# A change to a kernel

A Trainium2 kernel in raw Bass. Each change is traced through the code before it is run; then its result is given, and at the end why.

## The inputs

The reference program's inputs, by name, type and shape:

~~~text
L0_attn_inputs_embeds: float32 [8, 256, 128]
L0_attn_Wqkv: float32 [12, 384, 128]
L0_attn_bqkv: float32 [12, 384]
L0_attn_Wproj: float32 [12, 128, 128]
L0_attn_bproj: float32 [12, 128]
L0_ffn_q_w: float32 [128, 128]
L0_ffn_k_w: float32 [128, 128]
L0_ffn_v_w: float32 [128, 128]
L0_ffn_out_w: float32 [128, 128]
L0_ffn_gate_w: float32 [128, 128]
L0_ffn_gate_b: float32 [128]
L0_ffn_scale_w: float32 [16, 8]
L0_ffn_n1_g: float32 [128]
L0_ffn_n1_b: float32 [128]
L0_ffn_n2_g: float32 [128]
L0_ffn_n2_b: float32 [128]
L0_ffn_moe_gate_w: float32 [128, 8]
L0_ffn_moe_gate_b: float32 [8]
L0_ffn_w1: float32 [8, 128, 256]
L0_ffn_b1: float32 [8, 256]
L0_ffn_ln_g: float32 [8, 256]
L0_ffn_ln_b: float32 [8, 256]
L0_ffn_w2: float32 [8, 256, 128]
L0_ffn_b2: float32 [8, 128]
L0_ffn_res_scale: float32 [8]
~~~

## The kernel

This version passes the check below. Parts that the changes do not touch are left out, as marked.

~~~python
import numpy as np
import concourse.bass as bass
from concourse import mybir
from concourse.alu_op_type import AluOpType as ALU
from contextlib import ExitStack
fp32 = mybir.dt.float32
bf16 = mybir.dt.bfloat16
u32 = mybir.dt.uint32
ACT = mybir.ActivationFunctionType
AX = mybir.AxisListType
P = 128
B, T, C = 8, 256, 128
TT = T // P
NT = B * TT
L = 12
# ... lines 16 to 19 left out
GB = 4
Q4 = 4
QW = P // Q4
# ... lines 23 to 27 left out
CBQ, CBP, CKT, CVT, CQT, CPT, CQN = 0, 1, 2, 2 + C, 2 + 2 * C, 2 + 3 * C, 2 + 4 * C
CQB = CQN + C
WCOLS = CQB
BQ = C + B
def build(nc, x_d, lw_d, lb_d, fw, consts, out_d):
    ctx = ExitStack()
    with ctx:
# ... lines 35 to 38 left out
        X = sb("X", [P, B, TT, C])
        XT = sb("XT", [P, B, T])
        IR = sb("IR", [P, B, C])
        BR = sb("BR", [B, 2, 2 * C])
        KV = sb("KV", [P, 2 * C])
        MEAN = sb("MEAN", [P, B])
        MEAN0 = sb("MEAN0", [P, B])
        MSUM = sb("MSUM", [P, B])
        IDN = sb("IDN", [P, P])
        MASK = sb("MASK", [P, Q4, QW])
        DIAG = sb("DIAG", [B, B])
# ... lines 50 to 57 left out
        G = piece(B * C, B, C)
        RT = piece(B * C, B, C)
        IA = piece(2 * B * C, 2, B, C)
        U = piece(B * C, B, C)
        GV = piece(B * C, B, C)
        MF = piece(B * C, B, C)
        BT = piece(B * BQ, B, BQ)
        V8 = piece(B * C, B, C)
        WL = piece(2 * (WCOLS + B), 2, WCOLS + B)
# ... lines 67 to 73 left out
        OTS = sb("OTS", [P, 3, Q4, T])
        VT = sb("VT", [P, NT + TT, H, HD])
        VS = sb("VS", [P, NSLOT, TT, H, QW])
# ... lines 77 to 156 left out
        def bank(g, k):
            return PS[:, 4 * g + k, :]
        def batches(ap):
            return ap.rearrange("p (b c) -> p b c", b=GB)
        s_const = sem("const_loaded")
        s_x = [sem(f"x_loaded_{u}") for u in range(2)]
        s_w = [sem(f"layer_weights_loaded_{u}") for u in range(2)]
# ... lines 164 to 170 left out
        s_g = sem("gram_ready")
        s_mean = sem("mean_ready")
        s_p = sem("gv_done")
        s_pc = sem("gv_copied")
        s_row = sem("mean_keys_values_done")
        s_kv = sem("mean_keys_values_copied")
        s_v8 = sem("mean_values_spread")
        s_qbd = sem("mean_queries_done")
        s_qb = sem("mean_queries_ready")
        s_k = sem("ktv_done")
        s_m = sem("ktv_masked")
        s_r = sem("rt_done")
        s_rt = sem("rt_ready")
        s_b = sem("bt_done")
        s_bt = sem("bt_copied")
        s_a = sem("a_done")
        s_ia = sem("ia_ready")
        s_ym = sem("mean_update_done")
        s_u = sem("u_done")
        s_uc = sem("u_copied")
        s_gd = sem("gram_done")
# ... lines 192 to 291 left out
        def tile_experts(engine, first, n):
            return nc.values_load_multi_w_load_instructions(
                TEXPI[0:1, bass.ds(first, n)], engines=(engine,), min_val=0, max_val=E - 2,
# ... lines 295 to 299 left out
        cols = lambda i: slice(4 * P * i, 4 * P * (i + 1))
        flat = lambda ap: ap.rearrange("p a c -> p (a c)")
        XTF = XT[:].rearrange("p b t -> p (b t)")
        SROW = 3 * QW
        KEXP, KMAX = SROW + 3, 2 * QW + HD
        @block.sync
        def _(sp):
# ... lines 307 to 309 left out
            sp.dma_start(IDN[:], consts["ident"]).then_inc(s_const, 16)
            sp.dma_start(MASK[:], consts["mask"]).then_inc(s_const, 16)
            sp.dma_start(DIAG[:], consts["diag"]).then_inc(s_const, 16)
            sp.dma_start(B1F, fw["b1"].broadcast_to([3, E * F])).then_inc(s_eb, 16)
            sp.dma_start(ALF[:], consts["alf"]).then_inc(s_eb, 16)
            sp.dma_start(B2F, fw["b2"].broadcast_to([3, E * C])).then_inc(s_eb, 16)
            for u in range(2):
                sp.dma_start(WL[:, u, 0:WCOLS], lw_d[u]).then_inc(s_w[u], 16)
                sp.dma_start(BR[:, u, :], lb_d[u:u + 1, :].broadcast_to([B, 2 * C])).then_inc(s_w[u], 16)
            sp.wait_ge(s_vsz, 1)
            sp.dma_start(xs_d.rearrange("(p n) c -> p (n c)", p=P), VS[:].rearrange("p a b c d -> p (a b c d)")[:, 0:NS * C]).then_inc(s_zf, 16)
            for n in range(2):
                sp.dma_start(scr[n, :, :, :, B * T:].rearrange("h s d t -> (h s d) t").rearrange("(p r) t -> p r t", r=3),
                             VS[:].rearrange("p a b c d -> p (a b c d)").bitcast(bf16)[:, 0:3 * T].rearrange("p (r t) -> p r t", r=3)).then_inc(s_zf, 16)
            with sp.Fori(0, L // 2 - 1) as i:
                for u in range(2):
                    sp.wait_ge(s_mean, 2 * i + u + 2)
                    sp.dma_start(WL[:, u, 0:WCOLS], lw_d[bass.ds(2 * i + u + 2, 1)].rearrange("l p c -> p (l c)")).then_inc(s_w[u], 16)
                    sp.dma_start(BR[:, u, :], lb_d[bass.ds(2 * i + u + 2, 1), :].broadcast_to([B, 2 * C])).then_inc(s_w[u], 16)
# ... lines 329 to 333 left out
            sp.dma_start(ROWS[:], fw["rows"].broadcast_to([P, 4 * C]).rearrange("p (r c) -> p r c", r=4)).then_inc(s_we, 16)
            sp.dma_start(ER[:], fw["er"].broadcast_to([P, 3 * E]).rearrange("p (r c) -> p r c", r=3)).then_inc(s_we, 16)
# ... lines 336 to 339 left out
            def store_parts(half):
                sp.wait_ge(s_q3, (1, 4)[half])
                sp.wait_ge(s_k3, (1, 4)[half])
                t = (slice(0, 2 * T), slice(2 * T, B * T))[half]
# ... lines 344 to 359 left out
            def store_shift(n, slot, half):
                heads = slice(half * H // 2, (half + 1) * H // 2)
                sp.wait_ge(s_shd, 2 * n + half + 1)
                sp.dma_start(scm[slot, :, heads, :].rearrange("s h (q t) -> (h q) s t", q=TT), SH[:, half]).then_inc(s_shs[half], 16)
            def load_shift(n, slot, half):
                heads = slice(half * H // 2, (half + 1) * H // 2)
# ... lines 366 to 390 left out
            with sp.Fori(0, 2) as i:
# ... lines 392 to 396 left out
            sp.dma_start(SC_, consts["slots"].broadcast_to([P, E * NT + E * E + NX])).then_inc(s_sc, 16)
# ... lines 398 to 407 left out
            with sp.Fori(0, (NPAIR - 5) // 2) as i:
# ... lines 409 to 419 left out
        def _(pool):
            nc.gpsimd.memset(VS[:], 0.0).then_inc(s_vsz, 1)
            nc.gpsimd.memset(KV[:], 0.0).then_inc(s_zero, 1)
            nc.gpsimd.memset(V8[:], 0.0).then_inc(s_zero, 1)
            pool.wait_ge(s_const, 64)
            nc.gpsimd.tensor_copy(RT[:], IDN[:].unsqueeze(1).broadcast_to([P, B, C])).then_inc(s_zero, 1)
            nc.gpsimd.tensor_copy(IA[:, 1], IDN[:].unsqueeze(1).broadcast_to([P, B, C])).then_inc(s_zero, 1)
# ... lines 427 to 432 left out
            for full, parts in ((B1F, B1P), (B2F, B2P)):
                for r in range(3):
                    nc.gpsimd.tensor_copy(parts[0:3], full).then_inc(s_zb, 1)
                    done += 1
                    if r < 2:
                        pool.wait_ge(s_zb, done)
                        nc.gpsimd.tensor_scalar(TAKE[:, 0:full.shape[1]], parts[0:3], ALF[:, r:r + 1], None, ALU.mult).then_inc(s_zb, 1)
                        pool.wait_ge(s_zb, done + 1)
                        nc.gpsimd.tensor_tensor(full, full, TAKE[:, 0:full.shape[1]], ALU.add).then_inc(s_zb, 1)
# ... lines 442 to 451 left out
            def rstd(i):
                t = slice(4 * i, 4 * i + 4)
                pool.wait_ge(s_mv, i + 1)
                nc.gpsimd.tensor_scalar(VE[:, t], MV[:, t, 1], EPS, None, ALU.add).then_inc(s_ve, 1)
                pool.wait_ge(s_ve, i + 1)
                nc.gpsimd.tensor_tensor(RS[:, t], VE[:, t], NH[:, t], ALU.pow).then_inc(s_rs, 1)
            for i in range(4):
                rstd(i)
                if i % 2:
                    t = slice(4 * i, 4 * i + 4)
                    pool.wait_ge(s_rs, i + 1)
                    nc.gpsimd.tensor_tensor(VE[:, t], MV[:, t, 0], RS[:, t], ALU.mult).then_inc(s_nb0, 1)
                    pool.wait_ge(s_nb0, i // 2 + 1)
                    nc.gpsimd.tensor_scalar(NB[:, t], VE[:, t], -1.0, None, ALU.mult).then_inc(s_nb, 1)
# ... lines 466 to 473 left out
            def shift_parts(n, half, first=False):
                m = 2 * n + half
                pool.wait_ge(s_shb, m + 1)
                if not first:
# ... lines 478 to 498 left out
            with pool.Fori(0, 2) as i:
                for u in range(3):
                    pool_step(i, 1 + u)
            for i in range(4):
                pool.wait_ge(s_shd, 16)
                t = slice(4 * i, 4 * i + 4)
                pool.wait_ge(s_mv, i + 5)
                nc.gpsimd.tensor_scalar(VE[:, t], MV[:, t, 1], EPS, None, ALU.add).then_inc(s_ve, 1)
                pool.wait_ge(s_ve, i + 5)
                nc.gpsimd.tensor_tensor(RS[:, t], VE[:, t], NH[:, t], ALU.pow).then_inc(s_rs, 1)
            nc.gpsimd.tensor_tensor(XN, XN, ROWS[:, 3, :].unsqueeze(1).broadcast_to([P, NT, C]), ALU.add).then_inc(s_xb, 1)
# ... lines 510 to 512 left out
            def hidden_rstd(m, u):
                alone(pool, s_mv2, m + 1)
                nc.gpsimd.tensor_scalar(VE2[:, u], MV2[:, u, :, 1], EPS, None, ALU.add).then_inc(s_ve2, 1)
                alone(pool, s_ve2, m + 1)
                nc.gpsimd.tensor_tensor(RS2[:, u], VE2[:, u], NH[:, 0:2], ALU.pow).then_inc(s_rs2, 1)
            with pool.Fori(0, NPAIR // 2) as i:
# ... lines 519 to 524 left out
            def late_rstd(k):
                part, i = FINAL[k]
                t = slice(4 * i, 4 * i + 4)
                pool.wait_ge(s_mv, 8 + k + 1)
                nc.gpsimd.tensor_scalar(VE[:, t], MV[:, t, 1], EPS, None, ALU.add).then_inc(s_ve, 1)
                pool.wait_ge(s_ve, 8 + k + 1)
                nc.gpsimd.tensor_tensor(RS[:, t], VE[:, t], NH[:, t], ALU.pow).then_inc(s_rs, 1)
                if part == "block":
                    pool.wait_ge(s_rs, 8 + k + 1)
                    nc.gpsimd.tensor_tensor(VE[:, t], MV[:, t, 0], RS[:, t], ALU.mult).then_inc(s_nb0, 1)
                    pool.wait_ge(s_nb0, 2 + i + 1)
                    nc.gpsimd.tensor_scalar(NB[:, t], VE[:, t], -1.0, None, ALU.mult).then_inc(s_nb, 1)
            for u in range(2):
                pool.wait_ge(s_ys[u], 16 + 16 * ((NPAIR + 1 - u) // 2))
            gather(0)
            gather(1)
            late_rstd(0)
            gather(2)
            late_rstd(1)
            gather(3)
            for k in range(2, 8):
                late_rstd(k)
        @block.tensor
        def _(pe):
            mm = nc.tensor.matmul
            pe.wait_ge(s_const, 64)
            for g in range(2):
                pe.wait_ge(s_x[g], 32)
                for t in range(TT):
                    last = mm(batches(bank(g, 0)), AVG[:], X[:, GB * g:GB * (g + 1), t, :], start=t == 0, stop=t == TT - 1)
                last.then_inc(s_mrow, 1)
                for b in range(GB):
                    for t in range(TT):
                        last = mm(bank(g, 1)[:, b:b + 1], X[:, GB * g + b, t, :], AVG[:, 0:1], start=t == 0, stop=t == TT - 1)
                last.then_inc(s_mcol, 1)
            for g in range(2):
                pe.wait_ge(s_xc, 2 * g + 2)
                for b in range(GB):
                    xb = X[:, GB * g + b]
                    for t in range(TT):
                        last = mm(bank(g, 2)[:, b * C:(b + 1) * C], xb[:, t, :], xb[:, t, :], start=t == 0, stop=t == TT - 1)
                last.then_inc(s_gram, 1)
            for i, (g, k) in enumerate(((0, 3), (1, 3), (0, 0), (1, 0))):
                for j in range(2 * TT):
                    last = nc.tensor.transpose(bank(g, k)[:, j * P:(j + 1) * P], X[:, 2 * i + j // TT, j % TT, :], IDN[:])
                last.then_inc(s_xct, 1)
            pe.wait_ge(s_xt, 4)
            pe.wait_ge(s_zero, 5)
            def rt_product(l, u, g):
                if g == 0:
# ... lines 575 to 637 stand in the diff
                last.then_inc(s_r, 1)
            pe.wait_ge(s_ir, 2)
            for i in range(4):
                for b in (2 * i, 2 * i + 1):
                    last = mm(PS[:, i, (b % 2) * T:(b % 2 + 1) * T], IR[:, b, :], XT[:, b, :], start=True, stop=True)
                last.then_inc(s_h, 1)
            for i in range(4):
                pe.wait_ge((s_htv, s_hta)[i % 2], i // 2 + 1)
                for k in range(4):
                    last = nc.tensor.transpose(PS[:, 4 + i, k * P:(k + 1) * P], HT[:, 4 * i + k, :], IDN[:])
                last.then_inc(s_tok, 1)
            def turn_x1(i):
                pe.wait_ge(s_x1[i % 2], i // 2 + 1)
                for k in range(4):
                    last = nc.tensor.transpose(PS[:, i, k * P:(k + 1) * P], XN[:, 4 * i + k, :], IDN[:])
                last.then_inc(s_x1t, 1)
            turn_x1(0)
            turn_x1(1)
            pe.wait_ge(s_wf, 16 * 7)
            def project(w, bank_, i, done):
                pe.wait_ge(s_xtc, i + 1)
                mm(PS[:, bank_ + i, :], QW_[w][:], XTF[:, cols(i)], start=True, stop=True).then_inc(done, 1)
            queries = lambda i: project("qw", 4, i, s_q)
            keys = lambda i: project("kw", 0, i, s_kd)
            def query_scale(i):
                pe.wait_ge(s_qf, i + 1)
                mm(PS[:, 4 + i, :], SWB[:], flat(QF)[:, cols(i)], start=True, stop=True).then_inc(s_z, 1)
            queries(0)
            keys(0)
            turn_x1(2)
            queries(1)
            turn_x1(3)
            pe.wait_ge(s_swb, 1)
            query_scale(0)
            keys(1)
            query_scale(1)
            queries(2)
            keys(2)
            queries(3)
            query_scale(2)
            keys(3)
            query_scale(3)
            for i in range(4):
                pe.wait_ge(s_kf, i + 1)
                for k in range(4):
                    last = mm(PS[:, i, k * P:(k + 1) * P], XTF[:, (4 * i + k) * P:(4 * i + k + 1) * P], QW_["vw"][:], start=True, stop=True)
                last.then_inc(s_v, 1)
            def max_scores(M, j, slot, loaded):
# ... lines 686 to 688 left out
                for k in range(4):
                    h = 4 * (j // 2) + k
                    last = mm(PS[:, 2 * (j % 2) + k // 2, (k % 2) * T:(k % 2 + 1) * T],
                              QS[0:KMAX, slot, h, (j % 2) * P:(j % 2 + 1) * P], KS[0:KMAX, slot, h, :], start=True, stop=True)
                last.then_inc(s_mxd, 1)
            def shift_rows(n, half, slot):
                pe.wait_ge(s_max, 8 * n + 4 * half + 4)
                nm = NM[:, slot, half * H // 2:(half + 1) * H // 2, :].rearrange("p h q -> p (h q)")
                nc.tensor.transpose(PS[0:H, 7, 0:P], nm, IDN[:]).then_inc(s_mt, 1)
            def pv(b, j, slot, first):
# ... lines 699 to 701 left out
                if j % 2 == 0 and not (first and j == 0):
                    pe.wait_ge(s_ot, 4 * b + j // 2)
                for k in range(4):
                    last = mm(PS[QW * k:QW * (k + 1), 6, 0:T], VS[:, slot, j % 2, 4 * (j // 2) + k, :],
                              PT[:, (2 * j + k // 2) % 4, k % 2, :], start=j % 2 == 0, stop=j % 2 == 1)
                last.then_inc(s_pv, 1)
            def out_tokens(b, qt, slot):
                pe.wait_ge(s_ot, 4 * b + 4)
                for g in range(Q4):
                    last = nc.tensor.transpose(PS[:, 7, g * P:(g + 1) * P], OTS[:, slot, g, qt * P:(qt + 1) * P], IDN[:])
# ... lines 712 to 721 left out
            def outputs_turned(i):
                pe.wait_ge(s_max, 66)
                pe.wait_ge(s_on, 4 * i + 4)
                for k in range(4):
                    last = nc.tensor.transpose(PS[:, i, k * P:(k + 1) * P], ON[:, 4 * i + k, :], IDN[:])
                last.then_inc(s_ott, 1)
            def gate(i):
                pe.wait_ge(s_otc, i + 1)
                mm(PS[:, i, :], QW_["gw"][:], flat(OT)[:, cols(i)], start=True, stop=True).then_inc(s_gt, 1)
            def out_projection(i):
                pe.wait_ge(s_og, i + 1)
                for k in range(4):
                    last = mm(PS[:, i, k * P:(k + 1) * P], OT[:, 4 * i + k, :], QW_["ow"][:], start=True, stop=True)
                last.then_inc(s_at, 1)
            def x2_turned(i):
                pe.wait_ge(s_x2, i + 1)
                for k in range(4):
                    last = nc.tensor.transpose(PS[:, i, k * P:(k + 1) * P], X2[:, 4 * i + k, :], IDN[:])
                last.then_inc(s_x2t, 1)
            def logits(i):
                pe.wait_ge(s_x2c, i + 1)
                for n in range(4 * i, 4 * i + 4):
                    last = mm(PS[:, 5, n * E:(n + 1) * E], X2T[:, n * P:(n + 1) * P], MG[:], start=True, stop=True)
                last.then_inc(s_lg, 1)
            def pe_step(i, c, first=False, last=False, beside={}):
                b, r = NSLOT * i + c, c % NSLOT
                for j in range(8):
# ... lines 749 to 753 left out
                    for k in (0, 1):
                        if not (first and j == 0):
                            pe.wait_ge(s_exp, 16 * b + 2 * j + k - 1)
                        for hh in (0, 1):
                            h = 4 * (j // 2) + 2 * k + hh
                            o = mm(PS[:, 4 + k, hh * T:(hh + 1) * T], KS[0:KEXP, r, h, (j % 2) * P:(j % 2 + 1) * P],
                                   QS[0:KEXP, r, h, :], start=True, stop=True)
                        o.then_inc(s_qk, 1)
                    if j > 0:
                        pv(b, j - 1, r, first)
                    elif not first:
# ... lines 765 to 768 left out
                    if j == 3 and not first:
                        pe.wait_ge(s_shb, 16 if last else 2 * b + 3)
                        out_tokens(b - 1, 0, (c - 1) % NSLOT)
                    if j == 5 and not first:
                        pe.wait_ge(s_on, 2 * b - 1)
                        out_tokens(b - 1, 1, (c - 1) % NSLOT)
                    if j == 6 and not last:
                        if first:
# ... lines 777 to 782 left out
            pe_step(0, 0, first=True)
            with pe.Fori(0, 2) as i:
# ... lines 785 to 809 left out
            mm(rank, UNIT[:, 0], OH, start=True, stop=False)
            pe.wait_ge(s_pre, 4)
            mm(rank, UNIT[:, 1], SUMS[1][:, NT // 2 - 1:], start=False, stop=True).then_inc(s_rk, 1)
            def turn_x(h, u):
                pe.wait_ge(s_xs[u], 16 * h + 16)
                for k in range(2):
                    last = nc.tensor.transpose(PS[:, 4 + u, k * P:(k + 1) * P], XS[:, u, k], IDN[:])
                last.then_inc(s_xst, 1)
            def hidden(m, u, x):
                pe.wait_ge(s_xsc, m + 1)
                for k in range(2):
                    out = PS[:, u, k * F:(k + 1) * F]
                    mm(out, ONE3[:], B1P[:, bass.ds(x[k] * F, F)], start=True, stop=False)
                    last = mm(out, XST[:, u, k * P:(k + 1) * P], W1[:, bass.ds(x[k], 1), :].rearrange("p o f -> p (o f)"),
                              start=False, stop=True)
                last.then_inc(s_h1, 1)
            def turn_hidden(m, u):
                pe.wait_ge(s_nrm, m + 1)
                for c in range(FC):
                    for k in range(2):
                        last = nc.tensor.transpose(PS[:, 2 + u, (2 * c + k) * P:(2 * c + k + 1) * P], HN[:, u, k, c * P:(c + 1) * P], IDN[:])
                last.then_inc(s_td, 1)
            def output(m, u, x):
                pe.wait_ge(s_gl, m + 1)
                for k in range(2):
                    out = PS[:, 6 + u, k * C:(k + 1) * C]
                    mm(out, ONE3[:], B2P[:, bass.ds(x[k] * C, C)], start=True, stop=False)
                    for c in range(FC):
                        last = mm(out, GT[:, u, c, k * P:(k + 1) * P], W2[:, bass.ds(x[k], 1), c, :].rearrange("p o c -> p (o c)"),
                                  start=False, stop=c == FC - 1)
                last.then_inc(s_y, 1)
            pe.wait_ge(s_zb, 18)
            pe.wait_ge(s_te, 1)
            x = tile_experts(mybir.EngineType.PE, 0, 4)
            turn_x(0, 0)
            turn_x(0, 1)
            hidden(0, 0, x[0:2])
            turn_x(1, 0)
            hidden(1, 1, x[2:4])
            turn_hidden(0, 0)
            with pe.Fori(0, NPAIR // 2 - 1) as i:
                x = tile_experts(mybir.EngineType.PE, 4 * i, 8)
                for u in range(2):
                    m = 2 * i + u
                    turn_x(i + 1 + u, 1 - u)
                    hidden(m + 2, u, x[4 + 2 * u:6 + 2 * u])
                    turn_hidden(m + 1, 1 - u)
                    output(m, u, x[2 * u:2 * u + 2])
            m = NPAIR - 3
            x = tile_experts(mybir.EngineType.PE, 2 * m, 6)
            hidden(m + 2, 0, x[4:6])
            turn_hidden(m + 1, 1)
            output(m, 0, x[0:2])
            turn_hidden(m + 2, 0)
            output(m + 1, 1, x[2:4])
            output(m + 2, 0, x[4:6])
        @block.scalar
        def _(act):
            copy = lambda out, in_: nc.scalar.activation(out, in_, ACT.Copy)
            for i, (g, k) in enumerate(((0, 3), (1, 3), (0, 0), (1, 0))):
                act.wait_ge(s_xct, i + 1)
                copy(XT[:, 2 * i:2 * i + 2, :], bank(g, k).rearrange("p (b t) -> p b t", b=2)).then_inc(s_xt, 1)
# ... lines 872 to 892 stand in the diff
                for b in (2 * i, 2 * i + 1):
                    o = nc.scalar.activation(flat(HT)[:, b * T:(b + 1) * T], PS[:, i, (b % 2) * T:(b % 2 + 1) * T],
                                             ACT.Identity, bias=MSUM[:, b:b + 1])
                o.then_inc(s_hta, 1)
            for i in (1, 3):
                act.wait_ge(s_nb, i // 2 + 1)
                for k in range(4):
                    n = 4 * i + k
                    o = nc.scalar.activation(XN[:, n, :], PS[:, 4 + i, k * P:(k + 1) * P], ACT.Identity,
                                             scale=RS[:, n:n + 1], bias=NB[:, n:n + 1])
                o.then_inc(s_x1[1], 1)
                act.wait_ge(s_x1t, i)
                copy(XTF[:, cols(i - 1)], PS[:, i - 1, :]).then_inc(s_xtc, 1)
                act.wait_ge(s_x1t, i + 1)
                copy(XTF[:, cols(i)], PS[:, i, :]).then_inc(s_xtc, 1)
            def keys_scaled(i):
                act.wait_ge(s_kd, i + 1)
                nc.scalar.activation(flat(KF)[:, cols(i)], PS[:, i, :], ACT.Copy, scale=SCALE).then_inc(s_kf, 1)
                act.wait_ge(s_kf, i + 1)
                copy(KP[:, 0, cols(i)], flat(KF)[:, cols(i)]).then_inc(s_k1, 1)
            def tanh_scale(i):
                act.wait_ge(s_z, i + 1)
                nc.scalar.activation(flat(TH[:])[:, cols(i)], PS[:, 4 + i, :], ACT.Tanh, scale=0.5).then_inc(s_th, 1)
            def key_part_2(i):
                act.wait_ge(s_k1r, i + 1)
                copy(KP[:, 1, cols(i)], flat(KF)[:, cols(i)]).then_inc(s_k2, 1)
            def query_part_1(i):
                act.wait_ge(s_qs, i + 1)
                copy(QP[:, 0, cols(i)], flat(QF)[:, cols(i)]).then_inc(s_q1, 1)
            def query_part_2(i):
                act.wait_ge(s_q1r, i + 1)
                copy(QP[:, 1, cols(i)], flat(QF)[:, cols(i)]).then_inc(s_q2, 1)
            keys_scaled(0)
            tanh_scale(0)
            key_part_2(0)
            query_part_1(0)
            keys_scaled(1)
            query_part_2(0)
            tanh_scale(1)
            keys_scaled(2)
            for i in range(1, 4):
                key_part_2(i)
                query_part_1(i)
                if i < 3:
                    tanh_scale(i + 1)
                query_part_2(i)
# ... lines 939 to 951 left out
            def act_step(i, c, first=False, beside={}):
                b, r = NSLOT * i + c, c % NSLOT
                for j in range(8):
                    for k in (0, 1):
                        act.wait_ge(s_qk, 16 * b + 2 * j + k + 1)
                        if not (first and j < 2):
# ... lines 958 to 962 left out
                    elif j == 0 and not first:
# ... lines 964 to 966 left out
            act_step(0, 0, first=True)
            with act.Fori(0, 2) as i:
# ... lines 969 to 975 left out
                x2t_copied(i)
            act.wait_ge(s_rch, 12)
            nc.scalar.activation(R1[5][:], R1[4][:], ACT.Exp).then_inc(s_ed, 1)
            def gelu(m, u, x):
                alone(act, s_td, m + 1)
                for k in range(2):
                    for c in range(FC):
                        o = nc.scalar.activation(GT[:, u, c, k * P:(k + 1) * P], PS[:, 2 + u, (2 * c + k) * P:(2 * c + k + 1) * P], ACT.Gelu,
                                                 scale=LNW[:, 0, c, bass.ds(x[k], 1)], bias=LNW[:, 1, c, bass.ds(x[k], 1)])
                o.then_inc(s_gl, 1)
            def copy_output(h, u, m):
                act.wait_ge(s_ys[u], 16 * h + 16)
                act.wait_ge(s_y, m + 1)
                copy(YS[:, u].rearrange("p k c -> p (k c)"), PS[:, 6 + u, 0:2 * C]).then_inc(s_yc, 1)
            for u in range(2):
                nc.scalar.copy(RC[:, u, 0:1], IDN[:, 0:1]).then_inc(s_ys[u], 16)
            nc.scalar.activation(RC[:, 1, 1:2], IDN[:, 0:1], ACT.Gelu)
            act.wait_ge(s_te, 1)
            gelu(0, 0, tile_experts(mybir.EngineType.Activation, 0, 2))
            with act.Fori(0, NPAIR // 2) as i:
                x = tile_experts(mybir.EngineType.Activation, 4 * i, 8)
                for u in range(2):
                    m = 2 * i + 1 + u
                    gelu(m, 1 - u, x[2 + 2 * u:4 + 2 * u])
                    copy_output(i, u, m - 1)
            copy_output(NPAIR // 2, 0, NPAIR - 1)
            for i in range(4):
                act.wait_ge(s_nb, 2 + i + 1)
                for n in range(4 * i, 4 * i + 4):
                    o = nc.scalar.activation(ACC[:, n, :], ACC[:, n, :], ACT.Identity, scale=RS[:, n:n + 1], bias=NB[:, n:n + 1])
                o.then_inc(s_fo, 1)
        @block.vector
        def _(dve):
            tt = nc.vector.tensor_tensor
            for g in range(2):
                dve.wait_ge(s_mrow, g + 1)
                for t in range(TT):
                    xg = X[:, GB * g:GB * (g + 1), t, :]
                    if t == 0:
                        dve.wait_ge(s_mcol, g + 1)
                    tt(xg, xg, batches(bank(g, 0)), ALU.subtract).then_inc(s_xc, 1)
            for M, done in ((MEAN0, s_zero), (MEAN, s_mean)):
                for g in range(2):
                    o = nc.vector.tensor_copy(M[:, GB * g:GB * (g + 1)], bank(g, 1)[:, 0:GB])
                o.then_inc(done, 1)
            for g in range(2):
# ... lines 1022 to 1057 stand in the diff
            tt(MSUM[:], MEAN[:], MEAN0[:], ALU.add).then_inc(s_ms, 1)
            dve.wait_ge(s_ms, 1)
            for i in (0, 2):
                dve.wait_ge(s_h, i + 1)
                for b in (2 * i, 2 * i + 1):
                    o = nc.vector.tensor_scalar(flat(HT)[:, b * T:(b + 1) * T], PS[:, i, (b % 2) * T:(b % 2 + 1) * T],
                                                MSUM[:, b:b + 1], None, ALU.add)
                o.then_inc(s_htv, 1)
            dve.wait_ge(s_wf, 16 * 7)
            nc.vector.tensor_scalar(SWB[:], EM[:], SWC[:, 0:1], None, ALU.mult).then_inc(s_swb, 1)
            def statistics(src, i, k0):
                for k in range(4):
                    o = nc.vector.bn_stats(ST[:, 4 * i + k, :], src(k))
                o.then_inc(s_st, 1)
                dve.wait_ge(s_st, k0 + i + 1)
                for k in range(4):
                    o = nc.vector.bn_aggr(MV[:, 4 * i + k, :], ST[:, 4 * i + k, :])
                o.then_inc(s_mv, 1)
            for i in range(4):
                dve.wait_ge(s_tok, i + 1)
                statistics(lambda k: PS[:, 4 + i, k * P:(k + 1) * P], i, 0)
                if i in (2, 3):
                    j = 2 * i - 4
                    dve.wait_ge(s_rs, j + 1)
                    for k in range(4):
                        n = 4 * j + k
                        o = nc.vector.tensor_scalar(XN[:, n, :], PS[:, 4 + j, k * P:(k + 1) * P], MV[:, n, 0:1], RS[:, n:n + 1],
                                                    ALU.subtract, ALU.mult)
                    o.then_inc(s_x1[0], 1)
            def queries_copied(i):
                dve.wait_ge(s_q, i + 1)
                nc.vector.tensor_copy(flat(QF)[:, cols(i)], PS[:, 4 + i, :]).then_inc(s_qf, 1)
            def queries_scaled(i):
                q = flat(QF)[:, cols(i)]
                dve.wait_ge(s_th, i + 1)
                nc.vector.scalar_tensor_tensor(q, flat(TH[:])[:, cols(i)], 1.0, q, ALU.add, ALU.mult).then_inc(s_qs, 1)
            def query_rest_1(i):
                q = flat(QF)[:, cols(i)]
                dve.wait_ge(s_q1, i + 1)
                tt(q, q, QP[:, 0, cols(i)], ALU.subtract).then_inc(s_q1r, 1)
            def query_part_3(i):
                dve.wait_ge(s_q2, i + 1)
                tt(QP[:, 2, cols(i)], flat(QF)[:, cols(i)], QP[:, 1, cols(i)], ALU.subtract).then_inc(s_q3, 1)
            queries_copied(0)
            queries_copied(1)
            queries_scaled(0)
            query_rest_1(0)
# ... lines 1105 to 1124 left out
            def shift_part(n, half, first=False):
                m = 2 * n + half
                dve.wait_ge(s_mt, m + 1)
                if not first:
# ... lines 1129 to 1131 left out
                tt(SHF[:, half], PS[0:H, 7, 0:P], SH[:, half, 0], ALU.subtract).then_inc(s_shb, 1)
            def normalise(b, qt):
                dve.wait_ge(s_tr, 2 * b + qt + 1)
                o = PS[:, 7, :].rearrange("p (h d) -> p h d", d=QW)
                nc.vector.reciprocal(RC[:, qt, :], o[:, :, HD]).then_inc(s_rc, 1)
                dve.wait_ge(s_rc, 2 * b + qt + 1)
                tt(ON[:, bass.ds(2 * b + qt, 1), :].rearrange("p o (h d) -> p (o h) d", d=HD), o[:, :, 0:HD],
                   RC[:, qt, :].unsqueeze(2).broadcast_to([P, H, HD]), ALU.mult).then_inc(s_on, 1)
# ... lines 1140 to 1146 left out
            quad = lambda ap, i: ap[:, 4 * i:4 * i + 4, :]
# ... lines 1148 to 1151 left out
            def outputs_gated(i):
                dve.wait_ge(s_tg, i + 1)
                o = flat(OT)[:, cols(i)]
                stt(o, flat(TH[:])[:, cols(i)], 1.0, o, ALU.add, ALU.mult).then_inc(s_og, 1)
            def residual(i):
                dve.wait_ge(s_at, i + 1)
                stt(quad(X2, i), PS[:, i, :].rearrange("p (k c) -> p k c", k=4), 0.5, quad(XN, i), ALU.mult, ALU.add).then_inc(s_xp, 1)
                dve.wait_ge(s_xp, i + 1)
                statistics(lambda k: X2[:, 4 * i + k, :], i, 4)
            def x2_norm(i):
                dve.wait_ge(s_mv, 4 + i + 1)
                for n in range(4 * i, 4 * i + 4):
                    o = stt(X2[:, n, :], X2[:, n, :], MV[:, n, 0:1], ROWS[:, 0, :], ALU.subtract, ALU.mult)
# ... lines 1165 to 1167 left out
                for n in range(4 * i, 4 * i + 4):
                    o = stt(X2[:, n, :], X2[:, n, :], RS[:, n:n + 1], ROWS[:, 1, :], ALU.mult, ALU.add)
                o.then_inc(s_x2, 1)
            def dve_step(i, c, first=False, last=False, beside={}):
                b = NSLOT * i + c
                for j in range(8):
# ... lines 1174 to 1177 left out
                    if j == 3 and not first:
                        normalise(b - 1, 0)
                    if j == 5 and not first:
# ... lines 1181 to 1185 left out
            dve_step(0, 0, first=True)
            with dve.Fori(0, 2) as i:
# ... lines 1188 to 1190 left out
            nc.vector.tensor_scalar(GBH[:, 1:2], GBH[:, 0:1], 0.5, None, ALU.mult).then_inc(s_gbh, 1)
# ... lines 1192 to 1211 left out
            per = lambda a: a[:].unsqueeze(2).broadcast_to([P, NT, E])
            each = lambda r: ER[:, r, :].unsqueeze(1).broadcast_to([P, NT, E])
# ... lines 1214 to 1217 left out
            link(tt(lg, PS[:, 5, 0:NT * E].rearrange("p (n e) -> p n e", n=NT), each(0), ALU.add))
            link(red(top1, lg))
            link(tt(t8, lg, per(top1), ALU.is_equal))
            link(tt(t8, t8, each(2), ALU.mult))
            link(red(key1, t8))
            link(tt(t8, each(2), per(key1), ALU.is_equal))
            link(nc.vector.scalar_tensor_tensor(l2, t8, -3.0e38, lg, ALU.mult, ALU.add))
            link(red(top2, l2))
            link(tt(t8, l2, per(top2), ALU.is_equal))
            link(tt(t8, t8, each(2), ALU.mult))
            link(red(key2, t8))
            link(tt(diff[:], top2[:], top1[:], ALU.subtract))
            link(tt(key1[:], key1[:], key2[:], ALU.min))
            link(tt(OH[:, 0:NT], each(2), per(key1), ALU.is_equal))
# ... lines 1232 to 1236 left out
            for r in range(4):
                a, b, back = SUMS[1 - r % 2], SUMS[r % 2], 1 << r
                tt(b[:, NT // 2:], a[:, NT // 2:], a[:, NT // 2 - back:NT // 2 + NT - back], ALU.add).then_inc(s_pre, 1)
                if r < 3:
                    dve.wait_ge(s_pre, r + 1)
            link(tt(t8, OH[:, 0:NT], each(1), ALU.mult))
            link(red(RSC, t8, ALU.add))
            dve.wait_ge(s_ed, 1)
            link(nc.vector.tensor_scalar(key1[:], expd[:], 1.0, None, ALU.add))
            link(nc.vector.reciprocal(key2[:], key1[:]))
            link(tt(top1[:], expd[:], key2[:], ALU.mult))
            link(tt(WS[:], top1[:], key2[:], ALU.add))
            rank = PS[:, 1, 0:(NT + 1) * E].rearrange("p (n e) -> p n e", e=E)
            dve.wait_ge(s_rk, 1)
            link(tt(FULL, rank[:, NT, :].unsqueeze(2).broadcast_to([P, E, NT]), TILES, ALU.is_gt))
            link(red(NTILE, FULL, ALU.add))
            link(tt(BEFORE, LOWER, NTILE[:].unsqueeze(1).broadcast_to([P, E, E]), ALU.mult))
            link(red(START, BEFORE, ALU.add))
            link(stt(BASE, START[:].unsqueeze(1).broadcast_to([P, NT, E]), float(P), rank[:, 0:NT, :], ALU.mult, ALU.add))
            link(tt(BASE, BASE, OH[:, 0:NT], ALU.mult))
            link(red(SLOT, BASE, ALU.add))
            nc.vector.tensor_copy(SLOTI[:], SLOT[:]).then_inc(s_slot, 1)
            link(tt(LATER, TILE.unsqueeze(2).broadcast_to([P, NX, E - 2]), START[:, 2:E].unsqueeze(1).broadcast_to([P, NX, E - 2]), ALU.is_ge))
            link(red(TEXP, LATER, ALU.add))
            nc.vector.tensor_copy(TEXPI[:], TEXP[:]).then_inc(s_te, 1)
            link(tt(SW[:], RSC[:], WS[:], ALU.mult))
            link(nc.vector.tensor_scalar(diff[:], WS[:], 1.0, None, ALU.add))
            for n in range(NT):
                o = nc.vector.tensor_scalar(TH[:, n, :], X2[:, n, :], diff[:, n:n + 1], None, ALU.mult)
# ... lines 1266 to 1280 left out
            def hidden_normalise(m, u):
                dve.wait_ge(s_rs2, m + 1)
                for k in range(2):
                    o = nc.vector.tensor_scalar(HN[:, u, k, :], PS[:, u, k * F:(k + 1) * F], MV2[:, u, k, 0:1], RS2[:, u, k:k + 1],
                                                ALU.subtract, ALU.mult)
# ... lines 1286 to 1291 left out
            with dve.Fori(0, NPAIR // 2 - 1) as i:
# ... lines 1293 to 1301 left out
            for k, (part, i) in enumerate(FINAL):
                four = range(4 * i, 4 * i + 4)
                if part == "expert":
                    dve.wait_ge(s_got[i], 64)
                    for n in four:
                        o = stt(ACC[:, n, :], ACC[:, n, :], SW[:, n:n + 1], TH[:, n, :], ALU.mult, ALU.add)
# ... lines 1308 to 1311 left out
                    for n in four:
                        o = stt(ACC[:, n, :], ACC[:, n, :], MV[:, n, 0:1], ROWS[:, 2, :], ALU.subtract, ALU.mult)
                    o.then_inc(s_f2, 1)
                else:
                    dve.wait_ge(s_f2, i + 1)
                    dve.wait_ge(s_rs, 8 + FINAL.index(("expert", i)) + 1)
                    for n in four:
                        o = stt(ACC[:, n, :], ACC[:, n, :], RS[:, n:n + 1], XN[:, n, :], ALU.mult, ALU.add)
# ... lines 1320 to 1322 left out
def host_consts():
    mask = np.zeros((P, Q4, QW), np.float32)
    for i in range(P):
        q = i // QW
        a = (i % QW) // HD * HD
        mask[i, q, a:a + HD] = SCALE
    return {"avg": np.full((P, P), 1.0 / T, np.float32), "ident": np.eye(P, dtype=np.float32), "mask": mask,
            "diag": (np.eye(B) * T).astype(np.float32),
# ... lines 1331 to 1339 left out
def kernel(**inputs):
# ... lines 1341 to 1362 left out
    out = nc.dram_tensor("out", (B, T, C), fp32, kind="ExternalOutput").ap()
# ... lines 1364 to 1366 left out
~~~

## The check

Each version is built for the chip and then run in the instruction-level simulator with its race detector on. The run must end, and the outputs must be finite and agree with the reference within bounds. A version can fail by a data race, a semaphore race, a deadlock, NaN or inf, wrong values, a read of memory that it has not written, or a refusal by the build. The simulator fills memory that was never written with NaN and refuses most reads of bytes that still belong to an earlier tile.

## Change 1, to the kernel above

~~~diff
--- before.py
+++ after.py
@@ -575,63 +575,75 @@
                     pe.wait_ge(s_kv, l + 1)
                 else:
                     pe.wait_ge(s_qb, l + 1)
-                pe.wait_ge(s_rt, 2 * l + g + 1)
+                pe.wait_ge(s_rt, 2 * l + g - 1)
                 for n in range(GB * g, GB * (g + 1)):
                     last = mm(bank(g, 3)[:, (n % GB) * C:(n % GB + 1) * C], IA[:, 1 - u, n, :], RT[:, n, :], start=True, stop=True)
                 last.then_inc(s_r, 1)
-            with pe.Fori(0, L // 2) as i:
+            def pe_layer(i, u, first=False, last=False):
+                l = 2 * i + u
+                W = WL[:, u]
+                pe.wait_ge(s_w[u], 32 * i + 32)
+                pe.wait_ge(s_mean, l + 1)
+                mm(bank(0, 3)[0:B, 0:2 * C], MEAN[:], W[:, CKT:CKT + 2 * C], start=True, stop=True).then_inc(s_row, 1)
+                mm(bank(1, 3)[:, 0:B], W[:, CQT:CQT + C], MEAN[:], start=True, stop=True).then_inc(s_qbd, 1)
+                for g in range(2):
+                    pe.wait_ge(s_g, 2 * l + g + 1)
+                    for b in range(GB):
+                        last = mm(bank(g, 0)[:, b * C:(b + 1) * C], G[:, GB * g + b, :], W[:, CVT:CVT + C], start=True, stop=True)
+                    last.then_inc(s_p, 1)
+                if not first:
+                    rt_product(l, u, 0)
+                for g in range(2):
+                    pe.wait_ge(s_pc, 2 * l + g + 1)
+                    pe.wait_ge(s_v8, 2 * l + g + 1)
+                    for q in range(Q4):
+                        quad = slice(QW * q, QW * (q + 1))
+                        out = bank(g, 2)[quad, 0:GB * QW].rearrange("p (b j) -> p b j", b=GB)
+                        mm(out, W[:, CKT + QW * q:CKT + QW * (q + 1)], GV[:, GB * g:GB * (g + 1), quad], start=True, stop=False)
+                        last = mm(out, KV[:, quad], V8[:, GB * g:GB * (g + 1), quad], start=False, stop=True)
+                    last.then_inc(s_k, 1)
+                if not first:
+                    rt_product(l, u, 1)
+                for g in range(2):
+                    pe.wait_ge(s_m, 2 * l + g + 1)
+                    for b in range(GB):
+                        o = (b % 2) * BQ
+                        last = mm(bank(g, b // 2)[:, o:o + BQ], MF[:, GB * g + b, :], W[:, CQN:CQN + BQ], start=True, stop=True)
+                    last.then_inc(s_b, 1)
+                for g in range(2):
+                    pe.wait_ge(s_bt, 2 * l + g + 1)
+                    for b in range(GB):
+                        last = mm(bank(g, 2)[:, b * C:(b + 1) * C], BT[:, GB * g + b, 0:C], W[:, CPT:CPT + C], start=True, stop=True)
+                    last.then_inc(s_a, 1)
+                for g in range(2):
+                    n = GB * g
+                    own = BT[:].rearrange("p b c -> p (b c)")[:, n * BQ + C + n::BQ + 1][:, 0:GB]
+                    mm(bank(g, 0)[:, 0:GB], W[:, CPT:CPT + C], own, start=True, stop=True).then_inc(s_ym, 1)
+                if last:
+                    return
+                for g in range(2):
+                    pe.wait_ge(s_ia, 2 * l + g + 1)
+                    pe.wait_ge(s_rt, 2 * l + g + 1)
+                    for b in range(GB):
+                        n = GB * g + b
+                        last = mm(bank(g, 3)[:, b * C:(b + 1) * C], G[:, n, :], IA[:, u, n, :], start=True, stop=True)
+                    last.then_inc(s_u, 1)
+                for g in range(2):
+                    pe.wait_ge(s_uc, 2 * l + g + 1)
+                    for b in range(GB):
+                        n = GB * g + b
+                        last = mm(bank(g, 1)[:, b * C:(b + 1) * C], IA[:, u, n, :], U[:, n, :], start=True, stop=True)
+                    last.then_inc(s_gd, 1)
+            pe_layer(0, 0, first=True)
+            pe_layer(0, 1)
+            with pe.Fori(0, L // 2 - 2) as i:
                 for u in range(2):
-                    l = 2 * i + u
-                    W = WL[:, u]
-                    pe.wait_ge(s_w[u], 32 * i + 32)
-                    pe.wait_ge(s_mean, l + 1)
-                    mm(bank(0, 3)[0:B, 0:2 * C], MEAN[:], W[:, CKT:CKT + 2 * C], start=True, stop=True).then_inc(s_row, 1)
-                    mm(bank(1, 3)[:, 0:B], W[:, CQT:CQT + C], MEAN[:], start=True, stop=True).then_inc(s_qbd, 1)
-                    for g in range(2):
-                        pe.wait_ge(s_g, 2 * l + g + 1)
-                        for b in range(GB):
-                            last = mm(bank(g, 0)[:, b * C:(b + 1) * C], G[:, GB * g + b, :], W[:, CVT:CVT + C], start=True, stop=True)
-                        last.then_inc(s_p, 1)
-                    rt_product(l, u, 0)
-                    for g in range(2):
-                        pe.wait_ge(s_pc, 2 * l + g + 1)
-                        pe.wait_ge(s_v8, 2 * l + g + 1)
-                        for q in range(Q4):
-                            quad = slice(QW * q, QW * (q + 1))
-                            out = bank(g, 2)[quad, 0:GB * QW].rearrange("p (b j) -> p b j", b=GB)
-                            mm(out, W[:, CKT + QW * q:CKT + QW * (q + 1)], GV[:, GB * g:GB * (g + 1), quad], start=True, stop=False)
-                            last = mm(out, KV[:, quad], V8[:, GB * g:GB * (g + 1), quad], start=False, stop=True)
-                        last.then_inc(s_k, 1)
-                    rt_product(l, u, 1)
-                    for g in range(2):
-                        pe.wait_ge(s_m, 2 * l + g + 1)
-                        for b in range(GB):
-                            o = (b % 2) * BQ
-                            last = mm(bank(g, b // 2)[:, o:o + BQ], MF[:, GB * g + b, :], W[:, CQN:CQN + BQ], start=True, stop=True)
-                        last.then_inc(s_b, 1)
-                    for g in range(2):
-                        pe.wait_ge(s_bt, 2 * l + g + 1)
-                        for b in range(GB):
-                            last = mm(bank(g, 2)[:, b * C:(b + 1) * C], BT[:, GB * g + b, 0:C], W[:, CPT:CPT + C], start=True, stop=True)
-                        last.then_inc(s_a, 1)
-                    for g in range(2):
-                        n = GB * g
-                        own = BT[:].rearrange("p b c -> p (b c)")[:, n * BQ + C + n::BQ + 1][:, 0:GB]
-                        mm(bank(g, 0)[:, 0:GB], W[:, CPT:CPT + C], own, start=True, stop=True).then_inc(s_ym, 1)
-                    for g in range(2):
-                        pe.wait_ge(s_ia, 2 * l + g + 1)
-                        pe.wait_ge(s_rt, 2 * l + g + 3)
-                        for b in range(GB):
-                            n = GB * g + b
-                            last = mm(bank(g, 3)[:, b * C:(b + 1) * C], G[:, n, :], IA[:, u, n, :], start=True, stop=True)
-                        last.then_inc(s_u, 1)
-                    for g in range(2):
-                        pe.wait_ge(s_uc, 2 * l + g + 1)
-                        for b in range(GB):
-                            n = GB * g + b
-                            last = mm(bank(g, 1)[:, b * C:(b + 1) * C], IA[:, u, n, :], U[:, n, :], start=True, stop=True)
-                        last.then_inc(s_gd, 1)
+                    pe_layer(i + 1, u)
+            pe_layer(L // 2 - 1, 0)
+            pe_layer(L // 2 - 1, 1, last=True)
             for g in range(2):
+                pe.wait_ge(s_rt, 2 * (L - 1) + g + 1)
+                pe.wait_ge(s_ia, 2 * (L - 1) + g + 1)
                 for b in range(GB):
                     n = GB * g + b
                     last = mm(bank(g, 3)[:, b * C:(b + 1) * C], RT[:, n, :], IA[:, 1, n, :], start=True, stop=True)
@@ -872,21 +884,28 @@
             act.wait_ge(s_zero, 5)
             nc.scalar.copy(MSUM[:, 0:1], IDN[:, 0:1]).then_inc(s_rt, 1)
             nc.scalar.copy(MSUM[:, 1:2], IDN[:, 0:1]).then_inc(s_rt, 1)
-            with act.Fori(0, L) as l:
+            def act_layer(i, u, first=False, last=False):
+                l = 2 * i + u
                 for g in range(2):
                     act.wait_ge(s_p, 2 * l + g + 1)
                     copy(GV[:, GB * g:GB * (g + 1), :], batches(bank(g, 0))).then_inc(s_pc, 1)
-                for g in range(2):
-                    act.wait_ge(s_r, 2 * l + g + 1)
+                for g in range(0 if first else 2):
+                    act.wait_ge(s_r, 2 * l + g - 1)
                     copy(RT[:, GB * g:GB * (g + 1), :], batches(bank(g, 3))).then_inc(s_rt, 1)
                 for g in range(2):
                     act.wait_ge(s_b, 2 * l + g + 1)
                     copy(BT[:, GB * g:GB * (g + 1), :].rearrange("p (k b) c -> p k (b c)", k=2),
                          PS[:, 4 * g:4 * g + 2, 0:2 * BQ]).then_inc(s_bt, 1)
-                for g in range(2):
+                for g in range(0 if last else 2):
                     act.wait_ge(s_u, 2 * l + g + 1)
                     copy(U[:, GB * g:GB * (g + 1), :], batches(bank(g, 3))).then_inc(s_uc, 1)
-            pe_bias = lambda i: MSUM[:, 2 * i:2 * i + 1]
+            act_layer(0, 0, first=True)
+            act_layer(0, 1)
+            with act.Fori(0, L // 2 - 2) as i:
+                for u in range(2):
+                    act_layer(i + 1, u)
+            act_layer(L // 2 - 1, 0)
+            act_layer(L // 2 - 1, 1, last=True)
             act.wait_ge(s_ms, 1)
             for i in (1, 3):
                 act.wait_ge(s_h, i + 1)
@@ -1022,36 +1041,42 @@
                 dve.wait_ge(s_gram, g + 1)
                 nc.vector.tensor_copy(G[:, GB * g:GB * (g + 1), :], batches(bank(g, 2))).then_inc(s_g, 1)
             dve.wait_ge(s_zero, 5)
-            with dve.Fori(0, L // 2) as i:
+            def dve_layer(i, u, first=False, last=False):
+                l = 2 * i + u
+                dve.wait_ge(s_row, l + 1)
+                tt(KV[0:B, :], bank(0, 3)[0:B, 0:2 * C], BR[:, u, :], ALU.add).then_inc(s_kv, 1)
+                dve.wait_ge(s_qbd, l + 1)
+                nc.vector.tensor_scalar(WL[:, u, CQB:CQB + B], bank(1, 3)[:, 0:B], WL[:, u, CBQ:CBQ + 1], None, ALU.add).then_inc(s_qb, 1)
+                dve.wait_ge(s_kv, l + 1)
+                for g in range(2):
+                    tt(V8[0:B, GB * g:GB * (g + 1)], KV[0:B, C:].unsqueeze(1).broadcast_to([B, GB, C]),
+                       DIAG[:, GB * g:GB * (g + 1)].unsqueeze(2).broadcast_to([B, GB, C]), ALU.mult).then_inc(s_v8, 1)
+                for g in range(2):
+                    dve.wait_ge(s_k, 2 * l + g + 1)
+                    tt(MF[:, GB * g:GB * (g + 1), :].rearrange("p b (q j) -> p b q j", q=Q4),
+                       bank(g, 2)[:, 0:GB * QW].rearrange("p (b j) -> p b j", b=GB).unsqueeze(2).broadcast_to([P, GB, Q4, QW]),
+                       MASK[:].unsqueeze(1).broadcast_to([P, GB, Q4, QW]), ALU.mult).then_inc(s_m, 1)
+                for g in range(2):
+                    dve.wait_ge(s_a, 2 * l + g + 1)
+                    tt(IA[:, u, GB * g:GB * (g + 1), :], batches(bank(g, 2)),
+                       IDN[:].unsqueeze(1).broadcast_to([P, GB, C]), ALU.add).then_inc(s_ia, 1)
+                for g in range(2):
+                    dve.wait_ge(s_ym, 2 * l + g + 1)
+                    m = MEAN[:, GB * g:GB * (g + 1)]
+                    o = nc.vector.scalar_tensor_tensor(m, bank(g, 0)[:, 0:GB], WL[:, u, CBP:CBP + 1], m, ALU.add, ALU.add)
+                o.then_inc(s_mean, 1)
+                for g in range(0 if last else 2):
+                    dve.wait_ge(s_gd, 2 * l + g + 1)
+                    nc.vector.tensor_copy(G[:, GB * g:GB * (g + 1), :], batches(bank(g, 1))).then_inc(s_g, 1)
+            dve_layer(0, 0, first=True)
+            dve_layer(0, 1)
+            with dve.Fori(0, L // 2 - 2) as i:
                 for u in range(2):
-                    l = 2 * i + u
-                    dve.wait_ge(s_row, l + 1)
-                    tt(KV[0:B, :], bank(0, 3)[0:B, 0:2 * C], BR[:, u, :], ALU.add).then_inc(s_kv, 1)
-                    dve.wait_ge(s_qbd, l + 1)
-                    nc.vector.tensor_scalar(WL[:, u, CQB:CQB + B], bank(1, 3)[:, 0:B], WL[:, u, CBQ:CBQ + 1], None, ALU.add).then_inc(s_qb, 1)
-                    dve.wait_ge(s_kv, l + 1)
-                    for g in range(2):
-                        tt(V8[0:B, GB * g:GB * (g + 1)], KV[0:B, C:].unsqueeze(1).broadcast_to([B, GB, C]),
-                           DIAG[:, GB * g:GB * (g + 1)].unsqueeze(2).broadcast_to([B, GB, C]), ALU.mult).then_inc(s_v8, 1)
-                    for g in range(2):
-                        dve.wait_ge(s_k, 2 * l + g + 1)
-                        tt(MF[:, GB * g:GB * (g + 1), :].rearrange("p b (q j) -> p b q j", q=Q4),
-                           bank(g, 2)[:, 0:GB * QW].rearrange("p (b j) -> p b j", b=GB).unsqueeze(2).broadcast_to([P, GB, Q4, QW]),
-                           MASK[:].unsqueeze(1).broadcast_to([P, GB, Q4, QW]), ALU.mult).then_inc(s_m, 1)
-                    for g in range(2):
-                        dve.wait_ge(s_a, 2 * l + g + 1)
-                        tt(IA[:, u, GB * g:GB * (g + 1), :], batches(bank(g, 2)),
-                           IDN[:].unsqueeze(1).broadcast_to([P, GB, C]), ALU.add).then_inc(s_ia, 1)
-                    for g in range(2):
-                        dve.wait_ge(s_ym, 2 * l + g + 1)
-                        m = MEAN[:, GB * g:GB * (g + 1)]
-                        o = nc.vector.scalar_tensor_tensor(m, bank(g, 0)[:, 0:GB], WL[:, u, CBP:CBP + 1], m, ALU.add, ALU.add)
-                    o.then_inc(s_mean, 1)
-                    for g in range(2):
-                        dve.wait_ge(s_gd, 2 * l + g + 1)
-                        nc.vector.tensor_copy(G[:, GB * g:GB * (g + 1), :], batches(bank(g, 1))).then_inc(s_g, 1)
+                    dve_layer(i + 1, u)
+            dve_layer(L // 2 - 1, 0)
+            dve_layer(L // 2 - 1, 1, last=True)
             for g in range(2):
-                dve.wait_ge(s_r, 2 * L + g + 1)
+                dve.wait_ge(s_r, 2 * (L - 1) + g + 1)
                 tt(IR[:, GB * g:GB * (g + 1), :], batches(bank(g, 3)),
                    IDN[:].unsqueeze(1).broadcast_to([P, GB, C]), ALU.add).then_inc(s_ir, 1)
             dve.wait_ge(s_mean, L + 1)
~~~

### Trace

1. Inventory of the diff.
   - PE `rt_product`: the `s_rt` wait drops by 2. It touches `RT`, `IA` and bank(g,3).
   - PE loop: the body becomes `pe_layer(i, u, first, last)`. Layers 0, 1, 10 and 11 are unrolled, and `Fori(0, L // 2 - 2)` runs the rest with `i + 1`. `first` drops both `rt_product` calls; `last` drops the U and gram products. The U wait on `s_rt` becomes `2 * l + g + 1`.
   - PE tail: new waits on `s_rt` and `s_ia` at `2 * (L - 1) + g + 1`.
   - ACT: `act_layer`, with no RT copy when first and no U copy when last. The `s_r` wait becomes `2 * l + g - 1`, and the unused-looking `pe_bias` is removed.
   - DVE: `dve_layer`, with no G copy when last. The tail wait on `s_r` becomes `2 * (L - 1) + g + 1`.

2. Trip counts. The SP loop `sp.Fori(0, L // 2 - 1)` loads layers `2 * i + u + 2`. With an exclusive end, i = 0..4 gives layers 2..11, which is exactly what is needed. The new loop has end 4, so i = 0..3 and pairs 1..4, layers 2..9. Pairs 0 and 5 are outside it. All three engines run 12 layers in the same order.

3. `s_rt` and `s_r` by hand. The two `nc.scalar.copy(MSUM...)` lines stay, so `s_rt` starts at 2.
   - Layer 0: no product and no copy. U waits for 1 and 2, which the starting value meets.
   - Layer 1: `rt_product` waits `2 + g - 1` = 1, 2; `s_r` reaches 1, 2. ACT waits `s_r` 1, 2 and lifts `s_rt` to 3, 4. U waits 3, 4, so bank(g,3) has been read by ACT before U overwrites it.
   - Layer 6: the product waits 11, 12 (the layer 5 copies), and `s_r` becomes 11, 12. ACT waits 11, 12 and lifts `s_rt` to 13, 14; U waits 13, 14.
   - Layer 11: the product waits 21, 22, `s_r` becomes 21, 22, and `s_rt` becomes 23, 24.
   - Tail: PE waits `s_rt` 23, 24 and raises `s_r` to 23, 24. DVE waits 23, 24.
   Every number matches its producer, with no slack either way.

4. Is the skipped first product an identity in value? At layer 0 it read `IA[:, 1 - u]` = `IA[:, 1]`, filled from `IDN` by Pool, and `RT`, also filled from `IDN`. Its result is the identity, already in `RT`. Layer 1 reads `IA[:, 0]` from layer 0 and the Pool-written `RT`. `pe.wait_ge(s_zero, 5)` covers the Pool writes, since five increments (`KV`, `V8`, `RT`, `IA`, `MEAN0`) make up that 5. The values are unchanged.

5. Removed waits that go with the block: `rt_product` held the waits `s_kv >= l + 1` and `s_qb >= l + 1`. At layer 0 neither is now made. What did they protect?
   - `KV` read by `mm(out, KV[:, quad], V8...)`: PE waits `s_v8`, incremented by instructions that DVE issues after its own `dve.wait_ge(s_kv, l + 1)`. Ordered.
   - `WL[:, 0, CQB:CQB + B]`, written by the `s_qb` instruction. PE reads it through `W[:, CQN:CQN + BQ]`, because BQ = C + B spans those 8 columns. Only `s_m >= 1` stands before it. This is the real suspicion.
   DVE issues qb, then two V8 products, then MF. The Trainium skill (PSUM page) says the VectorE queue is strict FIFO. Its VectorE page says a next op that is held starts only after the pipe drains, but warns that the drain does not make a following same-engine read safe. Here the reader is PE, and the signal is the completion of an instruction three places later, with semaphore waits between. The MF increment comes from a later instruction's completion, whose own start depends on `s_k`, and `s_k` depends on `s_v8`. V8 follows qb in the queue, and intervening instructions separate them from the signal. The column write has finished well before `s_m` = 1. The neighbouring code is built on the same completion relation, for instance the two MEAN updates signalled once by `o.then_inc(s_mean, 1)`.

6. Banks (0,3) and (1,3) at layer 0. The row and query products write them and DVE reads them for `s_kv` and `s_qb`. The next PE write is U, after `s_ia >= g + 1`. Those increments come from DVE instructions later than both reads, so no collision appears. The earlier ACT reads of these banks for `XT` are closed by `pe.wait_ge(s_xt, 4)`.

7. Other banks at layer 0. bank(g,0): the ACT GV copy ends in `s_pc`, awaited before the k products and hence before the b products. bank(g,1): DVE read it for the means, and PE waits `s_mean` and `s_g`. bank(g,2): the `s_g` waits precede k. Each has a wait that does not depend on `rt_product`.

8. Last layer. U, its copy, the gram product and the G copy go together on PE, ACT and DVE. Totals are `s_u`, `s_uc` and `s_gd` at 22 and `s_g` at 2 + 22 = 24. The highest printed waits are `s_g` 24 at layer 11, and 22 for the other three at layer 10. The final `G` was not read by any printed line after the loop. Whether an omitted line such as 329 to 333 waits for a total of these semaphores cannot be seen.

9. PE tail. `RT` is complete at `s_rt` 23, 24, and `IA[:, 1]` of layer 11 at `s_ia` 23, 24 (two per layer, twelve layers). bank(g,3) was last read by that RT copy, and before it by the DVE reads that layer 11's `rt_product` waits for. The former U waits that ordered the tail are thus replaced in full. The later h products write PS 0..3 after `s_ir` 2. bank(0,0) was read by DVE before `IR`; bank(0,1) by ACT before `s_bt`, which PE awaited; banks (0,2) and (0,3) by DVE up to `s_ir`.

10. Weights and means. `s_w[u]` waits `32 * i + 32`: 32 for pair 0, 64 for the first loop trip, 192 for pair 5, against 32 + 5 * 32 = 192 supplied. The SP reload waits `s_mean >= 2 * i + u + 2`, reached when layer 2i + u has updated the mean; U and gram do not read `WL`. `s_mean` ends at 13 = L + 1.

11. Buffer reuse. `IA[:, u]` at layer l is rewritten after `s_a`, past the previous layer's `IA` readers in PE order. `RT` is rewritten by ACT only after `s_r` for the same group. `U` and `G` have fewer accesses, none added. `MSUM` is written by ACT before its first GV copy; DVE rewrites it after a chain through `s_pc`, `s_k` and the rest. The removed `pe_bias` has no printed use.

12. Cycles and operands. PE order p, rt0, k, rt1, b, a, ym, U, gram faces ACT order GV, RT, BT, U; each wait has its producer earlier. No new operand forms appear, only integer or shifted loop indices.

13. Weighing: no printed line yields a fault. The riskiest new access is PE's layer 0 read of the query-bias columns without an `s_qb` wait. It is closed by `pe.wait_ge(s_m, 2 * l + g + 1)` and DVE's in-order completion. What remains is an omitted wait on a semaphore total that shrank. The forecast is a pass.

Verdict before the run: it passes the check (chance of passing: 86 in 100).

### Result

The version deadlocked.

~~~text
DeadlockException: Deadlock detected!
simulate(): machine quiescent with 71 timeline(s) still parked — deadlock:
  core 0 I-3094: parked on SemWait { wait: SyncWait { sync_type: semaphore, id: 130, ant_name: Some("u_done"), wait_mode: sem_ge_imm, wait_value: Some(1), wait_reg: None }, receive_overhead_ns: 8 }
  core 0 I-4012: parked on SemWait { wait: SyncWait { sync_type: semaphore, id: 132, ant_name: Some("gram_done"), wait_mode: sem_ge_imm, wait_value: Some(1), wait_reg: None }, receive_overhead_ns: 7 }
[cut]
~~~

## Trying a fix

The two printed lines wait for `u_done` and `gram_done` to reach 1; the rest of the message is cut. These are ACT's `s_u` and DVE's `s_gd` waits of layer 0, so `s_ym` was reached on PE, but no U product ran. The new `pe_layer` takes a flag `last` and also assigns `last = mm(...)` for its increments. By `if last:` the name holds an instruction, which is true, so every call returns there and leaves out the U and gram products. ACT and DVE keep the flag and wait for them. A repair has to keep the flag apart from the instruction. Renaming the flag takes three lines. `act_layer`, `dve_layer` and the printed part of `pe_step` never reassign `last`.

~~~diff
--- before.py
+++ after.py
@@ -580,5 +580,5 @@
                     last = mm(bank(g, 3)[:, (n % GB) * C:(n % GB + 1) * C], IA[:, 1 - u, n, :], RT[:, n, :], start=True, stop=True)
                 last.then_inc(s_r, 1)
-            def pe_layer(i, u, first=False, last=False):
+            def pe_layer(i, u, first=False, final=False):
                 l = 2 * i + u
                 W = WL[:, u]
@@ -620,5 +620,5 @@
                     own = BT[:].rearrange("p b c -> p (b c)")[:, n * BQ + C + n::BQ + 1][:, 0:GB]
                     mm(bank(g, 0)[:, 0:GB], W[:, CPT:CPT + C], own, start=True, stop=True).then_inc(s_ym, 1)
-                if last:
+                if final:
                     return
                 for g in range(2):
@@ -641,5 +641,5 @@
                     pe_layer(i + 1, u)
             pe_layer(L // 2 - 1, 0)
-            pe_layer(L // 2 - 1, 1, last=True)
+            pe_layer(L // 2 - 1, 1, final=True)
             for g in range(2):
                 pe.wait_ge(s_rt, 2 * (L - 1) + g + 1)
~~~

With `final` untouched by the products, layers 0 to 10 issue U and gram, giving 22 increments each of `s_u` and `s_gd`, and only layer 11 returns early. The recounted `s_rt` and `s_r` waits then match their producers. What remains in doubt is a left-out line that waits for an old total, which the deadlock may have hidden, and the query-bias columns, read at layer 0 behind `s_m` alone. Neither shows in the printed code, so a pass is likely. Chance of passing: 85 in 100.

The patched version passed the check.

The pass confirms that the renamed flag cures the deadlock: the U and gram products are emitted for layers 0 to 10, and the unrolled first and last layers keep their shortcuts. Nothing is given up and no order is added. The forecast's two risks, an old total in a left-out line and the query-bias columns, did not show in the check. Those columns are not read behind `s_m` alone: before the k products PE has also waited for `s_v8`, which DVE raises from instructions that it issues after the column write. The patched version was not run on a chip.

## Why change 1 failed

The rule is Python name binding, and it comes from the code: a parameter is an ordinary local name, and an assignment in the body replaces the flag before a later test reads it. Before the change the same `last = mm(...)` lines were harmless, since the loop body had no flag of that name and no early return.

A chip would hang too, because the missing increments exist in no engine's stream. The Trainium skill's page on debugging hangs lists unsatisfiable semaphore waits as a usual cause. The failing version was not run on a chip.

The trace in hindsight. Step 8 went wrong: "U, its copy, the gram product and the G copy go together on PE, ACT and DVE", with totals of 22. It assumed that `if last:` tested the argument, so it counted increments of `s_u` and `s_gd` that PE never emits; their totals are 0.

Step 12's "each wait has its producer earlier" and step 13's pass rest on the same unread return, and so does step 3 where it counts on U's waits. So do step 1's "`last` drops the U and gram products", since every call drops them, and step 6's "The next PE write is U", since no U product is emitted. The end counts of steps 9 and 10, 23 and 24 for `s_rt` and `s_ia` and 13 for `s_mean`, are never reached either, since ACT and DVE stop in layer 0.

Step 5's worry over the missing `s_qb` wait is not the fault. Its "Only `s_m >= 1` stands before it" is false, since PE's `s_v8` waits stand before that read too. The patched version adds no such wait at layer 0 and passes, which settles nothing about the chip. That step leaned partly on the neighbouring code doing the same, which proves nothing by itself.

To carry over. When a loop body is moved into a builder function with new flag parameters, check whether the body assigns any of those names before the flag is tested. Then count the instructions actually emitted against the other engines' waits.
